# A change to a kernel

A Trainium2 kernel in raw Bass. Each change is traced through the code before it is run; then its result is given, and at the end why.

## The kernel

This version passes the check below. Parts that the changes do not touch are left out, as marked.

~~~python
from contextlib import ExitStack, contextmanager
import numpy as np
import concourse.bass as bass
from concourse import mybir
F32 = mybir.dt.float32
BF16 = mybir.dt.bfloat16
I32 = mybir.dt.int32
I16 = mybir.dt.int16
ALU = mybir.AluOpType
ACT = mybir.ActivationFunctionType
AX = mybir.AxisListType.X
ds = bass.ds
P = 128
N, E, D = 3125, 100000, 256
# ... lines 15 to 20 left out
NC = NQ * QC
ROWS = 112
GRP = NC // ROWS
R = 8
HD = 8
EPS = 1e-5
MMN = 512
WIN = 16
NW = NP // WIN
RUNS = 16
BIG = 3e38
UNIT = 256
PU = UNIT // P
PAIR = 2
NPAIR = NC // PAIR
# ... lines 36 to 41 stand in the diff
RW = D + 1 + 8
CW = 32
NCW = NP // CW
HI = 4
LO = NP // HI
HALF_LO = LO // 2
assert GRP * ROWS == NC
def tiles(eng, n, step):
    with eng.Fori(0, n // 2) as i:
        step(i * 2, 0)
        step(i * 2 + 1, 1)
    if n % 2:
        step(n - 1, 0)
def chain(eng, sem, base):
    count = [0]
    def link(ins):
        count[0] += 1
        ins.then_inc(sem, 1)
        eng.wait_ge(sem, base + count[0])
    return link
# ... lines 62 to 68 left out
    def sem(self, name):
        self.sems.append(self.nc.alloc_semaphore(name))
        return self.sems[-1]
# ... lines 72 to 83 left out
        block = self.shared
        @block.tensor
        def _(pe):
            pe.drain().then_inc(met, 1)
            pe.wait_ge(met, 3)
        @block.vector
        def _(v):
            v.drain().then_inc(met, 1)
            v.wait_ge(met, 3)
        @block.scalar
        def _(act):
            act.drain().then_inc(met, 1)
            act.wait_ge(met, 3)
# ... lines 97 to 102 left out
    def sb(self, ctx, name, shape, dt=F32):
        return ctx.enter_context(self.nc.sbuf_tensor(name, shape, dt))[(slice(None),) * len(shape)]
    def ps(self, ctx, name, shape, dt=F32):
        return ctx.enter_context(self.nc.psum_tensor(name, shape, dt))[(slice(None),) * len(shape)]
def load_inputs(g, c, targets, keys):
    nc, io = g.nc, g.io
    with ExitStack() as ctx:
# ... lines 110 to 118 left out
        lo = g.sb(ctx, "chunk_least", [P, GRP])
        hi = g.sb(ctx, "chunk_most", [P, GRP])
# ... lines 121 to 132 left out
        with nc.Block() as block:
# ... lines 134 to 164 left out
            def _(act):
                for dst, name in ((c.ident, "c_ident"), (c.nodes, "c_nodes"), (c.head32, "c_head32"),
                                  (c.winedge, "c_winedge"), (c.earlier, "c_earlier"),
                                  (c.head64, "c_head64"), (c.relation_ids, "c_types")):
                    act.dma_start(dst, io[name]).then_inc(loaded, 16)
                act.dma_start(step_of[0:ROWS, :, :, :], io["c_step"]).then_inc(loaded, 16)
            @block.gpsimd
            def _(pl):
                for t in rows.values():
                    pl.memset(t[:, :, :], -1)
                pl.memset(c.x[:, NT - 1, :], 0.0).then_inc(filled, 1)
                for k, (w, m) in enumerate(c.windows):
                    pl.wait_ge(ranged, k + 1)
                    pl.partition_all_reduce(m[:, :, :].rearrange("p a w -> p (a w)"),
                                            m[:, :, :].rearrange("p a w -> p (a w)"),
                                            P, bass.bass_isa.ReduceOp.max).then_inc(pool, 1)
# ... lines 181 to 193 left out
            def _(v):
# ... lines 195 to 198 left out
                nc.vector.tensor_copy(rows16, rows["dst"][:, :, :]).then_inc(short, 1)
# ... lines 200 to 202 left out
                nc.vector.scalar_tensor_tensor(out=keys16, in0=rowsf["dst"][:, :, :], scalar=float(R),
                                               in1=rowsf["edge_type_8"][:, :, :], op0=ALU.mult,
                                               op1=ALU.add).then_inc(short, 1)
# ... lines 206 to 219 left out
                link(nc.vector.tensor_reduce(hi[:, :], rowsf["dst"][:, :, :], AX, ALU.max))
# ... lines 221 to 223 left out
                link(nc.vector.tensor_tensor(rowsf["dst"][:, :, :], rowsf["dst"][:, :, :],
                                             rowsf["src"][:, :, :], ALU.add))
                link(nc.vector.tensor_reduce(lo[:, :], rowsf["dst"][:, :, :], AX, ALU.min))
# ... lines 227 to 298 left out
def load_bounds(eng, b, w, n=NQ, counted=2):
    first = eng.value_load(b[0:1, 0, ds(w, 1)], min_val=0, max_val=n - 2)
    end = eng.value_load(b[0:1, 1, ds(w, 1)], min_val=2, max_val=n)
    off = count_of(eng, b[0:1, counted, ds(w, 1)])
    return first, end, off
def load_spans(eng, table, w):
    span, _, b = table
    most = -(-NC // span)
    first = eng.value_load(b[0:1, 0, ds(w, 1)]).with_bounds(min_val=0, max_val=NC - 1)
    trips = eng.value_load(b[0:1, 1, ds(w, 1)]).with_bounds(min_val=1, max_val=most)
    off = count_of(eng, b[0:1, 2, ds(w, 1)]).with_bounds(min_val=1, max_val=b.shape[2] * most)
    return first, trips, off
def load_locked(eng, table, q, starts=True):
    span, _, b = table
# ... lines 313 to 315 left out
    trips = eng.value_load(b[0:1, 1, ds(q, 1)]).with_bounds(min_val=1, max_val=most)
    off = count_of(eng, b[0:1, 2, ds(q, 1)]).with_bounds(min_val=1, max_val=NW // DEEP * most)
    return firsts, trips, off
def load_steps(eng, b, n=NQ):
    return eng.value_load(b[0:1, 3, b.shape[2] - 1:b.shape[2]], min_val=2 * b.shape[2],
                          max_val=n * b.shape[2])
def count_edges(g, c, counts, cleared, staged):
    nc = g.nc
    with ExitStack() as ctx:
        hi = g.sb(ctx, "source_hi", [P, NC])
        lo = g.sb(ctx, "source_lo", [P, NC + SPAN])
# ... lines 327 to 329 left out
        zero = g.sb(ctx, "zero_columns", [P, MMN], BF16)
        out = g.sb(ctx, "counts_out", [P, 2, 2, HALF_LO])
        blank = g.sb(ctx, "blank_rows", [P, PU, D])
        acc = g.ps(ctx, "counts_acc", [P, 2, 2, MMN])
        cleared_s, blank_s = g.sem("rows_cleared"), g.sem("blank_ready")
        link_s = g.sem("count_chain")
        onehots, used = ([g.sem(f"count_onehots_{s}{k}") for k in range(2)] for s in ("ready", "used"))
        summed, evac = g.sem("count_window_summed"), g.sem("count_window_read")
        zeroed = g.sem("count_zeros_ready")
        stored = [g.sem(f"counts_stored{k}") for k in range(2)]
        with nc.Block() as block:
            @block.gpsimd
            def _(pl):
                nc.gpsimd.memset(blank, 0.0).then_inc(blank_s, 1)
                pl.wait_ge(blank_s, 1)
                for t in cleared:
                    n = t.shape[0] // UNIT
                    with pl.Fori(0, n) as i:
                        pl.dma_start(t[ds(i * UNIT, UNIT), :].rearrange("(k p) d -> p k d", p=P),
                                     blank).then_inc(cleared_s, 16)
                for j in range(MSPAN):
                    pl.dma_start(staged[:, NC + j, 0:D], blank[:, 0, :]).then_inc(cleared_s, 16)
                pl.wait_ge(cleared_s, 16 * (sum(t.shape[0] // UNIT for t in cleared) + MSPAN))
            @block.vector
            def _(v):
                link = chain(v, link_s, 0)
                nc.vector.memset(zero, 0.0).then_inc(zeroed, 1)
                nc.vector.memset(lo[:, NC:NC + SPAN], -1.0).then_inc(zeroed, 1)
                nc.vector.memset(key[:, NC:NC + SPAN], -1.0).then_inc(zeroed, 1)
                link(nc.vector.tensor_scalar(hi, c.src, float(LO), None, ALU.is_ge))
                for k in range(2, HI):
                    link(nc.vector.scalar_tensor_tensor(out=hi, in0=c.src, scalar=float(k * LO), in1=hi,
                                                        op0=ALU.is_ge, op1=ALU.add))
                link(nc.vector.scalar_tensor_tensor(out=lo[:, 0:NC], in0=hi, scalar=-float(LO), in1=c.src,
                                                    op0=ALU.mult, op1=ALU.add))
                link(nc.vector.scalar_tensor_tensor(out=key[:, 0:NC], in0=c.dst[:, 0:NC], scalar=float(HI), in1=hi,
                                                    op0=ALU.mult, op1=ALU.add))
                v.wait_ge(zeroed, 3)
                for s in used:
                    v.sem_inc(s, 1)
                def build(w, k, at, seen):
                    v.wait_ge(used[k], seen)
                    for j in range(SPAN):
                        nc.vector.tensor_scalar(oh_key[:, k, j, :], c.row_keys[:, ds(w * P, P)], key[:, ds(at + j, 1)],
                                                None, ALU.is_equal)
                        ins = nc.vector.tensor_scalar(oh_lo[:, k, j, :], c.nodes[:, 0:LO], lo[:, ds(at + j, 1)],
                                                      None, ALU.is_equal)
                    ins.then_inc(onehots[k], 1)
                def window(w, k):
                    first, trips, off = load_spans(v, c.spans[0], w)
                    with v.Fori(0, trips) as i:
                        build(w, k, (first + i * SPAN).with_bounds(min_val=0, max_val=NC - 1), off + i)
                tiles(v, NCW, window)
            @block.tensor
            def _(pe):
                pe.wait_ge(zeroed, 3)
                def add(k, seen):
# ... lines 387 to 392 left out
                    mm.then_inc(used[k], 1)
                def window(w, k):
                    first, trips, off = load_spans(pe, c.spans[0], w)
# ... lines 396 to 404 left out
                    mm.then_inc(summed, 1)
                tiles(pe, NCW, window)
            @block.scalar
            def _(act):
                act.sem_inc(evac, 2)
                for s in stored:
                    act.sem_inc(s, 16)
                def window(w, k):
                    act.wait_ge(summed, w + 1)
                    act.wait_ge(stored[k], (w - k) * 8 + 16)
                    nc.scalar.copy(out[:, k, :, :], acc[:, k, :, 0:HALF_LO]).then_inc(evac, 1)
                tiles(act, NCW, window)
            @block.sync
            def _(sp):
                def window(w, k):
                    sp.wait_ge(evac, w + 3)
                    sp.dma_start(counts[ds(w * CW, CW), :].rearrange("d (h n) -> (d h) n", n=LO),
                                 out[:, k, :, :].rearrange("p a n -> p (a n)")).then_inc(stored[k], 16)
                tiles(sp, NCW, window)
                for s in stored:
                    sp.wait_ge(s, 16 * (NCW // 2) + 16)
def statistics(g, name, src, mean, rstd):
    nc = g.nc
    with ExitStack() as ctx:
        st = g.sb(ctx, f"{name}_stats", [P, NT, 6])
        t = g.sb(ctx, f"{name}_tmp", [P, 3, NT])
        loop, link_s, var_s, root_s = (g.sem(f"{name}_{x}") for x in ("stats", "chain", "var", "root"))
        with nc.Block() as block:
            @block.vector
            def _(v):
# ... lines 435 to 450 left out
                nc.vector.reciprocal(rstd, t[:, 0, :]).then_inc(link_s, 1)
            @block.scalar
            def _(act):
                act.wait_ge(var_s, 1)
                nc.scalar.activation(t[:, 0, :], t[:, 1, :], ACT.Sqrt).then_inc(root_s, 1)
def normalize(g, name, c, src, dst, gain=None, shift=None, silu=False, add_to=None):
    nc = g.nc
    with ExitStack() as ctx:
# ... lines 459 to 463 left out
        link_s, ready, done = (g.sem(f"{name}_{x}") for x in ("nchain", "affine", "silu"))
        last = g.sem(f"{name}_written")
        at = tile_of
        links = 1 if gain is not None else 0
        links += 1 if shift is not None else 0
        with nc.Block() as block:
            @block.vector
            def _(v):
                def step(i, b):
# ... lines 473 to 485 left out
                    if shift is not None:
                        link(nc.vector.tensor_tensor(y[:, b, :], y[:, b, :], gain[:, :], ALU.mult))
                        nc.vector.tensor_tensor(y[:, b, :], y[:, b, :], shift[:, :],
                                                ALU.add).then_inc(ready, 1)
                    else:
                        nc.vector.tensor_tensor(y[:, b, :], y[:, b, :], gain[:, :],
                                                ALU.mult).then_inc(ready, 1)
                tiles(v, NT, step)
            if silu:
                @block.scalar
                def _(act):
                    act.sem_inc(done, 2)
                    def step(i, b):
                        act.wait_ge(ready, i + 1)
                        if add_to is None:
                            nc.scalar.activation(at(dst, i), y[:, b, :], ACT.Silu).then_inc(done, 1)
# ... lines 502 to 505 left out
            if add_to is not None:
                @block.gpsimd
                def _(pl):
                    pl.sem_inc(last, 2)
                    def step(i, b):
                        pl.wait_ge(done if silu else ready, i + 3 if silu else i + 1)
                        nc.gpsimd.tensor_tensor(at(add_to, i), at(add_to, i),
                                                z[:, b, :] if silu else y[:, b, :],
                                                ALU.add).then_inc(last, 1)
                    tiles(pl, NT, step)
def aggregate(g, name, c, counts, xn, wt, bias, h):
    nc = g.nc
    with ExitStack() as ctx:
# ... lines 519 to 526 left out
        agg, staged, turned, copied, projected, written, link_s = (
            g.sem(f"{name}_{x}") for x in ("agg", "stg", "trn", "cpy", "prj", "wrt", "chn"))
        with nc.Block() as block:
            @block.sync
            def _(sp):
                def step(t, b):
                    sp.wait_ge(agg, t + 1)
                    sp.dma_start(slab[:, b, :].rearrange("p (b n) -> p b n", n=P),
                                 counts[:, ds(t * P, P)].rearrange("(b p) n -> p b n", p=P)
                                 ).then_inc(loads[b], 16)
                tiles(sp, NT, step)
            @block.tensor
            def _(pe):
                for s in (agg, turned, projected):
                    pe.sem_inc(s, 2)
                def product(t, b, half):
                    pe.wait_ge(loads[b], (half + 1) * 16)
                    pe.wait_ge(staged, t + 1)
# ... lines 545 to 548 left out
                def project(t, b):
                    pe.wait_ge(staged, t + 3)
# ... lines 551 to 569 left out
            def _(v):
                v.sem_inc(staged, 2)
                v.sem_inc(written, 2)
                def mean(t, b):
# ... lines 574 to 578 left out
                    nc.vector.scalar_tensor_tensor(
                        out=st[:, b, :], in0=pa[:, b, 0:D], scalar=inv[:, b, 1:2],
                        in1=tile_of(xn, t), op0=ALU.mult, op1=ALU.add).then_inc(staged, 1)
# ... lines 582 to 593 left out
            def _(act):
                act.sem_inc(copied, 2)
                def step(t, b):
                    act.wait_ge(turned, t + 3)
                    act.wait_ge(projected, t + 1)
                    nc.scalar.copy(stT[:, b, :], pt[:, b, 0:D]).then_inc(copied, 1)
                tiles(act, NT, step)
def turn(g, name, c, src, dst=None, hidden=None, project=None):
# ... lines 602 to 605 left out
    with ExitStack() as ctx:
# ... lines 607 to 614 left out
        def place(t, n=1):
            at = (t if dst is not None else t % 4) * P
# ... lines 617 to 745 left out
            def _(act):
                for k in range(2 if softmax_of_top else 1):
                    act.wait_ge(shifted, k + 1)
                    nc.scalar.activation(p[:, :, :], p[:, :, :], ACT.Exp).then_inc(exped, 1)
def token_slots(g, name, gates, ne, total_rows, slots, shares, ranges):
# ... lines 751 to 753 left out
    with ExitStack() as ctx:
# ... lines 755 to 765 left out
        loaded, filled, masked, summed, link_s = (
# ... lines 767 to 770 left out
            def _(act):
                act.dma_start(tri, g.io["c_tri"]).then_inc(loaded, 16)
                act.dma_start(marks, g.io["c_marks"]).then_inc(loaded, 16)
            @block.gpsimd
            def _(pl):
                nc.gpsimd.memset(ones, 1.0).then_inc(filled, 1)
            @block.tensor
            def _(pe):
                pe.wait_ge(loaded, 32)
                pe.wait_ge(filled, 1)
                pe.wait_ge(masked, 1)
                for k, w in enumerate((tri, ones)):
                    mm = nc.tensor.matmul(pp[:, k, 0:NT * ne], w, mask.rearrange("p t e -> p (t e)"),
                                          start=True, stop=True)
                mm.then_inc(summed, 1)
# ... lines 786 to 846 left out
        def _(sp):
            weights.fetch(sp, 0, 0)
        @block.gpsimd
        def _(pl):
            for t in range(NT):
                for k in range(2):
                    nc.gpsimd.indirect_dma_start(rows_in, bass.IndirectOffsetOnAxis(ap=slots[:, k, t:t + 1], axis=0),
                                                 src[:, t, 0:D], None).then_inc(sent, 16)
            pl.wait_ge(sent, 32 * NT)
# ... lines 856 to 860 left out
        landed = [g.sem(f"{name}_landed{b}") for b in range(depth)]
# ... lines 862 to 864 left out
            def _(pl):
                for t in range(NT):
                    if t >= depth:
                        pl.wait_ge(added, 2 * (t - depth + 1))
                    for k in range(2):
                        nc.gpsimd.indirect_dma_start(got[:, t % depth, k, :], None, rows_out,
                                                     bass.IndirectOffsetOnAxis(ap=slots[:, k, t:t + 1], axis=0)
                                                     ).then_inc(landed[t % depth], 16)
            @block.vector
            def _(v):
                for t in range(NT):
                    v.wait_ge(landed[t % depth], 32 * (t // depth + 1))
                    for k in range(2):
                        nc.vector.scalar_tensor_tensor(out=x[:, t, :], in0=got[:, t % depth, k, :],
                                                       scalar=shares[:, k, t:t + 1], in1=x[:, t, :],
                                                       op0=ALU.mult, op1=ALU.add).then_inc(added, 1)
                        v.wait_ge(added, 2 * t + k + 1)
# ... lines 882 to 894 left out
        py = g.ps(ctx, f"{name}_py", [P, PU, MMN])
        ready, bias_in, loaded, turned, x_ready, summed, gelu_done, y_done, y_read, stored = (
            g.sem(f"{name}_{s}") for s in ("ready", "bias_in", "loaded", "turned", "x_ready", "summed", "gelu_done",
                                           "y_done", "y_read", "stored"))
# ... lines 899 to 907 left out
            def _(pl):
                nc.gpsimd.memset(ones, 1.0).then_inc(ready, 1)
# ... lines 910 to 1016 left out
        py = g.ps(ctx, f"{name}_py", [P, 4, MMN])
# ... lines 1018 to 1130 left out
        summed, reduced, ready, row = (g.sem(f"{name}_{s}") for s in ("summed", "reduced", "col", "row"))
# ... lines 1132 to 1171 left out
        staged, summed, q_out, k_exp, v_out, ctx_done, ones_in, masked, folded = (
            g.sem(f"{name}_{s}") for s in ("staged", "summed", "q_out", "k_exp", "v_out", "ctx_done",
                                           "ones", "masked", "folded"))
        with nc.Block() as block:
            @block.gpsimd
            def _(pl):
                nc.gpsimd.memset(ones, 1.0).then_inc(ones_in, 1)
                def step(t, b):
                    pl.wait_ge(summed, t + 1)
                    nc.gpsimd.tensor_copy(st[:, b, :, :], xT[:, :, ds(t * P, P)]).then_inc(staged, 1)
                tiles(pl, NT, step)
# ... lines 1183 to 1229 left out
            def _(act):
                act.sem_inc(k_exp, 2)
                def step(t, b):
                    act.wait_ge(summed, t + 3)
                    act.wait_ge(ctx_done, t + 1)
                    nc.scalar.copy(tile_of(q, t), pqk[:, b, 0:D]).then_inc(q_out, 1)
                    nc.scalar.activation(ek[:, b, :], pqk[:, b, D:2 * D], ACT.Exp).then_inc(k_exp, 1)
                tiles(act, NT, step)
# ... lines 1238 to 1260 left out
        link_s, shifted, exped = (g.sem(f"{name}_{s}") for s in ("chain", "shifted", "exped"))
# ... lines 1262 to 1265 left out
            def _(v):
                link = chain(v, link_s, 0)
                link(nc.vector.tensor_reduce(m, qh, AX, ALU.max))
                nc.vector.tensor_tensor(qh, qh, mb, ALU.subtract).then_inc(shifted, 1)
                v.wait_ge(exped, 1)
                link(nc.vector.tensor_reduce(m, qh, AX, ALU.add))
                link(nc.vector.reciprocal(m, m))
                nc.vector.scalar_tensor_tensor(out=qh, in0=qh, scalar=scale, in1=mb,
                                               op0=ALU.mult, op1=ALU.mult).then_inc(shifted, 1)
            @block.scalar
            def _(act):
                act.wait_ge(shifted, 1)
                nc.scalar.activation(q, q, ACT.Exp).then_inc(exped, 1)
# ... lines 1279 to 1284 left out
        link_s, per_head, var, root = (g.sem(f"{name}_{s}") for s in ("chain", "stats", "var", "root"))
# ... lines 1286 to 1314 left out
            def _(act):
                act.wait_ge(var, 1)
                nc.scalar.activation(t[:, 0, :], t[:, 1, :], ACT.Sqrt).then_inc(root, 1)
# ... lines 1318 to 1362 left out
            def _(pe):
                for i in range(KT):
                    for r in range(R):
                        for k in range(KT):
                            mm = nc.tensor.matmul(ps[:, i, r * 2 * HD:(r + 1) * 2 * HD],
                                                  wrel[:, r, k, i * P:(i + 1) * P], attn[:, k, :],
                                                  start=(k == 0), stop=(k == KT - 1))
                mm.then_inc(done, 1)
            @block.vector
            def _(v):
                v.wait_ge(done, 1)
                for i in range(KT):
                    for a in range(2):
                        nc.vector.tensor_copy(
                            wt[:, i, R * D + a * R * HD:R * D + (a + 1) * R * HD].rearrange("p (r h) -> p r h", h=HD),
                            ps[:, i, 0:2 * R * HD].rearrange("p (r a h) -> p r a h", a=2, h=HD)[:, :, a, :]
                        ).then_inc(read, 1)
                v.wait_ge(read, 2 * KT)
# ... lines 1381 to 1391 left out
        staged, turned, copied, summed, read_a, read_v = (
            g.sem(f"{name}_{s}") for s in ("staged", "turned", "copied", "summed", "read_a", "read_v"))
# ... lines 1394 to 1397 left out
            def _(pl):
                def step(t, b):
                    pl.wait_ge(turned, t + 1)
                    nc.gpsimd.tensor_copy(st[:, b, :], tile_of(xn, t)).then_inc(staged, 1)
                tiles(pl, NT, step)
# ... lines 1403 to 1484 left out
        link_s = g.sem(f"{name}_chain")
        with nc.Block() as block:
            @block.vector
            def _(v):
                link = chain(v, link_s, 0)
                link(nc.vector.tensor_copy(parts[:, :, 0, :], src))
                link(nc.vector.tensor_tensor(rest, src, parts[:, :, 0, :], ALU.subtract))
                link(nc.vector.tensor_copy(parts[:, :, 1, :], rest))
                link(nc.vector.tensor_tensor(rest, rest, parts[:, :, 1, :], ALU.subtract))
                link(nc.vector.tensor_copy(parts[:, :, 2, :], rest))
class TargetGather:
    def __init__(self, g, name, ctx, c, parts, cols):
        self.nc, self.c, self.parts, self.cols = g.nc, c, parts, cols
        self.oh = g.sb(ctx, f"{name}_oh", [P, QC, P], BF16)
# ... lines 1499 to 1539 left out
def gather_sources(g, name, ctx, c, block, table, staged, raw):
# ... lines 1541 to 1546 left out
    landed, kept = ([g.sem(f"{name}_{s}{b}") for b in range(deep)] for s in ("landed", "kept"))
    src_ready, taken = g.sem(f"{name}_src_ready"), g.sem(f"{name}_taken")
    @block.gpsimd
    def _(pl):
        def take(i):
            b, r = i % deep, i // deep
            pl.wait_ge(landed[b], (r + 1) * 16 * group)
            nc.gpsimd.tensor_copy(raw[:, i * group:(i + 1) * group, :], got[:, b, :, D + 1:RW]).then_inc(taken, 1)
        for i in range(count):
# ... lines 1556 to 1560 left out
            for j in range(group):
                at = i * group + j
                nc.gpsimd.indirect_dma_start(got[:, b, j, :], None, rows_of,
                                             bass.IndirectOffsetOnAxis(ap=c.row[:, at:at + 1], axis=0)
                                             ).then_inc(landed[b], 16)
# ... lines 1566 to 1570 left out
    def _(sp):
        for i in range(count):
            b, r = i % deep, i // deep
            sp.wait_ge(landed[b], (r + 1) * 16 * group)
            sp.dma_start(staged[:, i * group:(i + 1) * group, :], got[:, b, :, :]).then_inc(kept[b], 16)
        for b in range(deep):
            sp.wait_ge(kept[b], 16 * len(range(b, count, deep)))
    return src_ready
def score_edges(g, name, c, keys, near, src_ready, scores):
    nc = g.nc
    wide = KSPAN * P
    with ExitStack() as ctx:
        key = g.sb(ctx, f"{name}_key", [P, DEEP, wide], I16)
        ids = g.sb(ctx, f"{name}_ids", [P, NW])
        oh = g.sb(ctx, f"{name}_oh", [P, DEEP, wide], BF16)
# ... lines 1586 to 1589 left out
        landed = [g.sem(f"{name}_landed{k}") for k in range(DEEP)]
        onehot, rows, taken, added = (g.sem(f"{name}_{s}") for s in ("onehot", "rows", "taken", "added"))
        ids_in, cleared, leaky, final = (g.sem(f"{name}_{s}") for s in ("ids_in", "cleared", "leaky", "final"))
        with g.block() as block:
            @block.scalar
            def _(act):
                act.dma_start(ids, g.io["c_key_ids"]).then_inc(ids_in, 16)
                with act.Fori(0, NW // DEEP) as q:
                    firsts, trips, off = load_locked(act, c.spans[2], q)
                    with act.Fori(0, trips) as u:
                        for k in range(DEEP):
                            at = (firsts[k] + u * KSPAN).with_bounds(min_val=0, max_val=NC - 1)
                            act.wait_ge(onehot, (off + u) * DEEP + k + 1)
                            act.dma_start(key[:, k, :], keys[ds(at * P, wide)].rearrange("(a n) -> a n", a=1)
                                          .to_broadcast([P, wide])).then_inc(landed[k], 16)
            @block.tensor
            def _(pe):
                with pe.Fori(0, NW // DEEP) as q:
                    trips, off = load_locked(pe, c.spans[2], q, starts=False)[1:]
                    with pe.Fori(0, trips) as u:
                        pe.wait_ge(taken, off + u)
                        for k in range(DEEP):
                            pe.wait_ge(onehot, (off + u) * DEEP + DEEP + k + 1)
                            for j in range(KSPAN):
                                at = (k * KSPAN + j) * 3 * HD
# ... lines 1615 to 1619 left out
            def _(v):
# ... lines 1621 to 1626 left out
                with v.Fori(0, NW // DEEP) as q:
                    firsts, trips, off = load_locked(v, c.spans[2], q)
                    with v.Fori(0, trips) as u:
                        n = (off + u) * DEEP
                        for k in range(DEEP):
                            v.wait_ge(landed[k], (off + u) * 16)
                            nc.vector.tensor_scalar(oh[:, k, :], key[:, k, :], ids[:, ds(q * DEEP + k, 1)], None,
                                                    ALU.is_equal).then_inc(onehot, 1)
# ... lines 1635 to 1639 left out
                        for k in range(DEEP):
                            at = (firsts[k] + u * KSPAN).with_bounds(min_val=0, max_val=NC - 1)
# ... lines 1642 to 1647 left out
                real = scores[:, 0:NC, :]
                nc.vector.tensor_tensor(real, real, own[:, 0:NC, :], ALU.add).then_inc(cleared, 1)
# ... lines 1650 to 1653 left out
                nc.vector.tensor_scalar(valid, c.dst[:, tail:NC], 0.0, None, ALU.is_ge).then_inc(leaky, 1)
# ... lines 1655 to 1658 left out
def run_maxima(g, name, c, scores, targets, out):
# ... lines 1660 to 1665 left out
    with ExitStack() as ctx:
# ... lines 1667 to 1671 left out
        row = g.sb(ctx, f"{name}_row", [1, 2, RUNS, HD])
        into = g.sb(ctx, f"{name}_into", [1, RUNS, HD])
        first = g.sb(ctx, f"{name}_first", [P, 1])
# ... lines 1675 to 1678 left out
        staged, turned, spread, link_s, ends_in, row_out, into_in, col_out, scanned, back_st, back_t, back = (
            g.sem(f"{name}_{x}") for x in ("staged", "turned", "spread", "chain", "ends", "row", "into",
# ... lines 1681 to 1683 left out
        def loads(eng, k):
            for r in range(k, RUNS, 2):
                eng.dma_start(t[r * HD:(r + 1) * HD, :],
                              targets[r * length:(r + 1) * length + 2].rearrange("(a n) -> a n", a=1)
                              .to_broadcast([HD, length + 2])).then_inc(loaded[k], 16)
        with nc.Block() as block:
            @block.sync
            def _(sp):
                loads(sp, 0)
            @block.gpsimd
            def _(pl):
                def stage(i, b):
                    pl.wait_ge(turned, i + 1)
                    nc.gpsimd.tensor_copy(st[:, b, :, :].rearrange("p c (r h) -> p c r h", h=HD),
                                          by_run(scores)[:, ds(i * per, per), :, :]).then_inc(staged, 1)
# ... lines 1699 to 1707 left out
            def _(pe):
                pe.sem_inc(turned, 2)
                pe.sem_inc(back_t, 2)
                def flip(ready, read, done):
                    def step(i, b):
                        pe.wait_ge(ready, i + 1)
# ... lines 1714 to 1731 left out
            def _(act):
                loads(act, 1)
                act.sem_inc(spread, 2)
                def step(i, b):
                    act.wait_ge(turned, i + 3)
                    nc.scalar.copy(s[:, ds(i * per * P, per * P)], pt[:, b, 0:per * P]).then_inc(spread, 1)
                tiles(act, ns, step)
            @block.vector
            def _(v):
# ... lines 1741 to 1754 left out
                for k in range(2):
# ... lines 1756 to 1766 left out
                    for h in range(HD):
                        if k == 0:
                            frm, to = slice(0, RUNS - 1), slice(1, RUNS)
                        else:
                            frm, to = slice(RUNS - 1, 0, -1), slice(RUNS - 2, None, -1)
# ... lines 1772 to 1790 left out
    return eng.If(eng.value_load(c.unsorted, min_val=0, max_val=1) > 0)
def window_maxima(g, name, c, scores, flat, out):
    nc = g.nc
    half = NW // 2
    with ExitStack() as ctx:
# ... lines 1796 to 1804 left out
        with nc.Block() as block:
            @block.gpsimd
            def _(pl):
                nc.gpsimd.memset(out, 0.0).then_inc(loaded, 1)
            @block.vector
            def _(v):
                def spread(w, q, j, g0):
                    v.wait_ge(turned, g0 * PAIR + j + 1)
                    nc.vector.scalar_tensor_tensor(
# ... lines 1814 to 1817 left out
                        op0=ALU.is_equal, op1=ALU.mult).then_inc(won_s, 1)
# ... lines 1819 to 1877 left out
def greatest_by_target(g, name, c, parts, out):
    nc = g.nc
    with ExitStack() as ctx:
        tg = TargetGather(g, name, ctx, c, parts, HD)
        pgj = tg.pg[:, 0:QC * HD].rearrange("p (j n) -> p j n", j=QC)
        with nc.Block() as block:
            @block.vector
            def _(v):
                with if_unsorted(v, c):
# ... lines 1887 to 1893 left out
                    with v.Fori(0, NT) as b:
                        first, end, off = load_bounds(v, c.bounds[0], b)
                        tg.build(v, b, first, first + off)
                        with v.Fori(first + 1, end) as q:
                            tg.build(v, b, q, q + off)
                            take(q - 1, q + off)
                        take(end - 1, end + off)
            @block.tensor
            def _(pe):
                with if_unsorted(pe, c):
                    pe.sem_inc(tg.turned, 1)
                    pe.sem_inc(tg.rows, 1)
                    with pe.Fori(0, NT) as b:
                        first, end, off = load_bounds(pe, c.bounds[0], b)
                        tg.tensor_block(pe, b, first, end, off)
            @block.scalar
# ... lines 1910 to 1939 stand in the diff
                with sp.Fori(0, NT) as b:
# ... lines 1941 to 1982 stand in the diff
                    link(nc.vector.tensor_tensor(
                        res[:, k, :].rearrange("p (h d) -> p h d", h=HD),
                        acc[:, k, 0:D].rearrange("p (h d) -> p h d", h=HD),
                        den[:, k, 1, :].rearrange("p (h o) -> p h o", o=1).to_broadcast([P, HD, D // HD]),
                        ALU.mult))
                    nc.vector.tensor_tensor(tile_of(x, b), tile_of(x, b), res[:, k, :],
                                            ALU.add).then_inc(out_s, 1)
# ... lines 1990 to 2003 stand in the diff
                    nc.tensor.matmul(acc[:, k, 0:P], zero, zero, start=True, stop=False,
                                     skip_group_check=True)
                    nc.tensor.matmul(acc[:, k, P:2 * P], zero, zero, start=False, stop=False,
                                     skip_group_check=True)
# ... lines 2008 to 2018 stand in the diff
def add_into(g, name, x, y):
    done = g.sem(f"{name}_done")
    with g.block() as block:
        @block.vector
        def _(v):
            g.nc.vector.tensor_tensor(x, x, y, ALU.add).then_inc(done, 1)
            v.wait_ge(done, 1)
def load(g, name, pairs):
    with g.nc.Block() as block:
        sems = [g.sem(f"{name}_load{k}") for k in range(2)]
        @block.sync
        def _(sp):
            for dst, src in pairs[0::2]:
                sp.dma_start(dst, src).then_inc(sems[0], 16)
            sp.wait_ge(sems[0], 16 * len(pairs[0::2]))
        @block.scalar
        def _(act):
            for dst, src in pairs[1::2]:
                act.dma_start(dst, src).then_inc(sems[1], 16)
            if pairs[1::2]:
                act.wait_ge(sems[1], 16 * len(pairs[1::2]))
def over_partitions(vec):
    return vec.rearrange("(a n) -> a n", a=1).to_broadcast([P, vec.shape[0]])
def by_rows(w):
    return w.rearrange("(k p) n -> p k n", p=P)
def build_program(nc, io, out):
    g, c = Program(nc, io), Names()
    targets = nc.dram_tensor("targets", (NC * P + 2,), I16, kind="Internal").ap()
    keys = nc.dram_tensor("target_keys", ((NC + KSPAN) * P,), I16, kind="Internal").ap()
# ... lines 2048 to 2050 left out
    staged = nc.dram_tensor("edge_rows", (P, NC + MSPAN, RW), F32, kind="Internal").ap()
# ... lines 2052 to 2055 left out
    with ExitStack() as ctx:
# ... lines 2057 to 2059 left out
        c.nodes = g.sb(ctx, "node_ids", [P, NP], I16)
# ... lines 2061 to 2066 left out
        c.dst = g.sb(ctx, "dst_f", [P, NC + MSPAN])
        c.row = g.sb(ctx, "table_row", [P, NC], I32)
# ... lines 2069 to 2076 left out
        with ExitStack() as own:
# ... lines 2078 to 2084 left out
            with nc.Block() as block:
                @block.gpsimd
                def _(pl):
                    nc.gpsimd.memset(c.ones, 1.0).then_inc(filled, 1)
                    nc.gpsimd.memset(c.xn, 1.0).then_inc(filled, 1)
                    nc.gpsimd.memset(c.dst, -1.0).then_inc(filled, 1)
# ... lines 2091 to 2106 left out
                    def _(pl):
                        nc.gpsimd.memset(x1, 1.0).then_inc(filled, 1)
# ... lines 2109 to 2132 left out
        with ExitStack() as own:
# ... lines 2134 to 2148 left out
            shares = g.sb(own, "shares0", [P, 2, NT])
            ranges = g.sb(own, "ranges0", [1, 2, ne], I32)
            token_slots(g, "slot0", gates, ne, rows_in.shape[0] - UNIT, slots, shares, ranges)
            weights = WideWeights(g, "wide0", own, io["L0_ffn_W1"], io["L0_ffn_W2"], io["L0_ffn_b1_c"], 1024)
# ... lines 2153 to 2157 left out
        with ExitStack() as own:
# ... lines 2159 to 2170 left out
                    def _(v):
                        for k in range(KT):
                            for a in range(2):
                                nc.vector.tensor_scalar(attn[:, k, a * HD:(a + 1) * HD], mask[:, k, :],
                                                        acol[:, k, a:a + 1], None, ALU.mult)
# ... lines 2176 to 2183 left out
            weights = g.sb(own, "scores", [P, NC + MSPAN, HD])
            scores = weights[:, 0:NC, :]
            g.end_of_stage()
            with ExitStack() as inner:
# ... lines 2188 to 2194 left out
                load(g, "mix1", [(wkv[:, :, 0:D], by_rows(io["L1_mix_wk_t"])), (wkv[:, :, D:2 * D], by_rows(io["L1_mix_wv_t"])),
                                 (wq, by_rows(io["L1_mix_wq"])), (wo, by_rows(io["L1_mix_wo_t"])),
                                 (bo, over_partitions(io["L1_mix_bo"]))] +
                     [(t[:, (a * 4 + k) * 64:(a * 4 + k + 1) * 64], over_partitions(io[f"L1_mix_ln_{n}_{s}"]))
                      for t, s in ((gain, "g"), (shift, "b")) for a, n in enumerate(("k", "v")) for k in range(4)])
                with g.sharing() as block:
                    src_ready = gather_sources(g, "srcs", inner, c, block, table, staged, scores)
# ... lines 2202 to 2209 left out
                        add_into(g, "addmix", c.x, h)
                    score_edges(g, "sco", c, keys, near, src_ready, weights)
            g.end_of_stage()
            greatest = g.sb(own, "greatest", [P, NC, HD])
            run_maxima(g, "runs", c, scores, targets, greatest)
            g.end_of_stage()
            with ExitStack() as inner:
                node_max = g.sb(inner, "node_max", [P, NT, HD])
                window_maxima(g, "win", c, scores, max_rows, node_max)
                parts = g.sb(inner, "maxp_parts", [P, NT, 3, HD], BF16)
                split_exactly(g, "maxp", parts, node_max)
# ... lines 2221 to 2228 stand in the diff
            logits = g.sb(own, "logits1", [P, NT, ne])
            gates = g.sb(own, "gates1", [P, NT, ne])
            w1 = g.sb(own, "rw1", [P, KT, P])
            b1 = g.sb(own, "rb1", [P, 1])
            w2 = g.sb(own, "rw2", [P, ne])
            b2 = g.sb(own, "rb2", [P, ne])
            xT = g.sb(own, "xT2", [P, KT, NP])
            load(g, "moe1", [(w1, by_rows(io["L1_ffn_router_w1"])),
                             (b1, io["L1_ffn_router_b1"].rearrange("(p o) -> p o", o=1)),
                             (w2, io["L1_ffn_router_w2"]), (b2, over_partitions(io["L1_ffn_router_b2"]))])
            normalize(g, "ln4", c, c.x, c.xn)
            turn(g, "route1", c, c.xn, dst=xT, hidden=(w1, b1), project=(w2, ne, b2, logits))
# ... lines 2241 to 2244 left out
        with nc.Block() as block:
            @block.sync
            def _(sp):
                sp.dma_start(out[0:(NT - 1) * P, :].rearrange("(t p) d -> p t d", p=P),
                             c.x[:, 0:NT - 1, :]).then_inc(done, 16)
                sp.dma_start(out[(NT - 1) * P:N, :], c.x[0:LAST, NT - 1, :]).then_inc(done, 16)
                sp.wait_ge(done, 32)
class Names:
    pass
def constants():
    f = np.float32
    step = np.zeros((ROWS, 5, 2, GRP), f)
    for k, (size, n) in enumerate(((QC, NQ), (PAIR, NPAIR), (1, NC), (1, NC), (1, NC))):
# ... lines 2258 to 2290 left out
def kernel(**inputs):
# ... lines 2292 to 2304 left out
    io = {n: nc.dram_tensor(n, a.shape, _mybir.dt.from_np(a.dtype), kind="ExternalInput").ap()
# ... lines 2306 to 2310 left out
~~~

## The check

Each version is built for the chip and then run in the instruction-level simulator with its race detector on. The run must end, and the outputs must be finite and agree with the reference within bounds. A version can fail by a data race, a semaphore race, a deadlock, NaN or inf, wrong values, a read of memory that it has not written, or a refusal by the build. The simulator fills memory that was never written with NaN and refuses most reads of bytes that still belong to an earlier tile.

## Change 1, to the kernel above

~~~diff
--- before.py
+++ after.py
@@ -36,6 +36,7 @@
 HALF = NT // 2
 SPAN = 9
 MSPAN = 17
+MPART = 4
 KSPAN = 5
 GROUP = 7
 DEEP = 4
@@ -1910,30 +1911,24 @@
             def _(act):
                 with if_unsorted(act, c):
                     tg.scalar_steps(act)
-def edge_weights(g, name, scores, greatest):
-    nc = g.nc
-    less = g.sem(f"{name}_less")
-    with nc.Block() as block:
-        @block.vector
-        def _(v):
-            nc.vector.tensor_tensor(scores, scores, greatest, ALU.subtract).then_inc(less, 1)
-        @block.scalar
-        def _(act):
-            act.wait_ge(less, 1)
-            nc.scalar.activation(scores, scores, ACT.Exp).then_inc(less, 1)
-def weighted_messages(g, name, c, staged, weights, x):
-    nc = g.nc
+def weighted_messages(g, name, c, staged, scores, greatest, x):
+    nc = g.nc
+    parts = [(j, min(j + MPART, MSPAN)) for j in range(0, MSPAN - MPART + 1, MPART)]
+    parts[-1] = (parts[-1][0], MSPAN)
+    np_ = len(parts)
     with ExitStack() as ctx:
-        row = g.sb(ctx, f"{name}_row", [P, MSPAN, D])
+        row = g.sb(ctx, f"{name}_row", [P, MSPAN, RW])
         msg = g.sb(ctx, f"{name}_msg", [P, MSPAN, D + HD])
+        to = g.sb(ctx, f"{name}_to", [P, MSPAN])
+        mine = g.sb(ctx, f"{name}_mine", [P, P], I16)
         oh = g.sb(ctx, f"{name}_oh", [P, MSPAN, P])
         zero = g.sb(ctx, f"{name}_zero", [P, P])
         den = g.sb(ctx, f"{name}_den", [P, 2, 2, HD])
         res = g.sb(ctx, f"{name}_res", [P, 2, D])
         acc = g.ps(ctx, f"{name}_acc", [P, 2, MMN])
-        landed = [g.sem(f"{name}_landed{j}") for j in range(MSPAN)]
-        weighed, shares, used, summed, out_s, link_s, zeroed = (
-            g.sem(f"{name}_{s}") for s in ("weighed", "shares", "used", "summed", "out", "chain", "zeroed"))
+        landed = [g.sem(f"{name}_landed{q}") for q in range(np_)]
+        weighed, shares, used, summed, out_s, link_s, ready = (
+            g.sem(f"{name}_{s}") for s in ("weighed", "shares", "used", "summed", "out", "chain", "ready"))
         with nc.Block() as block:
             @block.sync
             def _(sp):
@@ -1941,42 +1936,42 @@
                     first, trips, off = load_spans(sp, c.spans[1], b)
                     with sp.Fori(0, trips) as i:
                         at = (first + i * MSPAN).with_bounds(min_val=0, max_val=NC - 1)
-                        for j in range(MSPAN):
-                            sp.wait_ge(weighed, (off + i) * MSPAN + j + 1)
-                            sp.dma_start(row[:, j, :], staged[:, ds(at + j, 1), 0:D].rearrange("p c d -> p (c d)")
-                                         ).then_inc(landed[j], 16)
+                        for q, (lo, hi) in enumerate(parts):
+                            sp.wait_ge(weighed, (off + i) * np_ + q + 1)
+                            sp.dma_start(row[:, lo:hi, :], staged[:, ds(at + lo, hi - lo), :]).then_inc(landed[q], 16)
             @block.scalar
             def _(act):
-                act.sem_inc(shares, MSPAN)
-                act.wait_ge(zeroed, 2)
+                act.sem_inc(shares, np_)
+                act.wait_ge(ready, 3)
                 with act.Fori(0, NT) as b:
                     first, trips, off = load_spans(act, c.spans[1], b)
                     with act.Fori(0, trips) as i:
                         at = (first + i * MSPAN).with_bounds(min_val=0, max_val=NC - 1)
-                        for j in range(MSPAN):
-                            act.wait_ge(used, (off + i) * MSPAN + j + 1)
-                            nc.scalar.copy(msg[:, j, D:D + HD], weights[:, ds(at + j, 1), :].rearrange("p a h -> p (a h)")
-                                           ).then_inc(shares, 1)
+                        for q, (lo, hi) in enumerate(parts):
+                            act.wait_ge(used, (off + i) * np_ + q + 1)
+                            nc.scalar.activation(msg[:, lo:hi, D:D + HD], scores[:, ds(at + lo, hi - lo), :], ACT.Exp)
+                            nc.scalar.copy(to[:, lo:hi], c.dst[:, ds(at + lo, hi - lo)]).then_inc(shares, 1)
             @block.vector
             def _(v):
-                v.sem_inc(weighed, 2 * MSPAN)
-                nc.vector.memset(weights[:, NC:NC + MSPAN, :], 0.0).then_inc(zeroed, 1)
-                nc.vector.memset(zero, 0.0).then_inc(zeroed, 1)
-                v.wait_ge(zeroed, 2)
-                def visit(b, at, n):
-                    for j in range(MSPAN):
-                        v.wait_ge(used, n * MSPAN + j + 1)
-                        nc.vector.tensor_scalar(oh[:, j, :], c.nodes[:, ds(b * P, P)],
-                                                c.dst[:, ds(at + j, 1)], None, ALU.is_equal)
-                        w = weights[:, ds(at + j, 1), :].rearrange("p a h -> p (a h)")
-                        v.wait_ge(landed[j], n * 16)
+                v.sem_inc(weighed, 2 * np_)
+                nc.vector.memset(zero, 0.0).then_inc(ready, 1)
+                nc.vector.memset(scores[:, NC:NC + MSPAN, :], 0.0).then_inc(ready, 1)
+                real = scores[:, 0:NC, :]
+                nc.vector.tensor_tensor(real, real, greatest, ALU.subtract).then_inc(ready, 1)
+                def visit(n):
+                    for q, (lo, hi) in enumerate(parts):
+                        v.wait_ge(shares, n * np_ + q + 1)
+                        for j in range(lo, hi):
+                            nc.vector.tensor_scalar(oh[:, j, :], mine, to[:, j:j + 1], None, ALU.is_equal)
+                        v.wait_ge(landed[q], n * 16)
                         nc.vector.tensor_tensor(
-                            msg[:, j, 0:D].rearrange("p (h d) -> p h d", h=HD),
-                            row[:, j, :].rearrange("p (h d) -> p h d", h=HD),
-                            w.rearrange("p (h o) -> p h o", o=1).to_broadcast([P, HD, D // HD]),
+                            msg[:, lo:hi, 0:D].rearrange("p c (h d) -> p c h d", h=HD),
+                            row[:, lo:hi, 0:D].rearrange("p c (h d) -> p c h d", h=HD),
+                            msg[:, lo:hi, D:D + HD].rearrange("p c (h o) -> p c h o", o=1)
+                            .to_broadcast([P, hi - lo, HD, D // HD]),
                             ALU.mult).then_inc(weighed, 1)
                 def result(b, k):
-                    link = chain(v, link_s, b * 3)
+                    link = chain(v, link_s, b * 4 + 1)
                     v.wait_ge(summed, b + 1)
                     link(nc.vector.tensor_scalar(den[:, k, 0, :], acc[:, k, D:D + HD], 1e-12, None, ALU.add))
                     link(nc.vector.reciprocal(den[:, k, 1, :], den[:, k, 0, :]))
@@ -1990,14 +1985,16 @@
                 v.sem_inc(out_s, 2)
                 def block_of(b, k):
                     first, trips, off = load_spans(v, c.spans[1], b)
+                    nc.vector.tensor_copy(mine, c.nodes[:, ds(b * P, P)]).then_inc(link_s, 1)
+                    v.wait_ge(link_s, b * 4 + 1)
                     with v.Fori(0, trips) as i:
-                        visit(b, (first + i * MSPAN).with_bounds(min_val=0, max_val=NC - 1), off + i)
+                        visit(off + i)
                     result(b, k)
                 tiles(v, NT, block_of)
             @block.tensor
             def _(pe):
-                pe.sem_inc(used, 2 * MSPAN)
-                pe.wait_ge(zeroed, 2)
+                pe.sem_inc(used, 2 * np_)
+                pe.wait_ge(ready, 1)
                 def block_of(b, k):
                     first, trips, off = load_spans(pe, c.spans[1], b)
                     pe.wait_ge(out_s, b + 1)
@@ -2008,11 +2005,12 @@
                     nc.tensor.matmul(acc[:, k, 2 * P:2 * P + HD], zero, zero[:, 0:HD], start=False,
                                      stop=False, skip_group_check=True)
                     with pe.Fori(0, trips) as i:
-                        for j in range(MSPAN):
-                            pe.wait_ge(shares, (off + i) * MSPAN + j + 1)
-                            pe.wait_ge(weighed, (off + i) * MSPAN + MSPAN + j + 1)
-                            nc.tensor.matmul(acc[:, k, 0:D + HD], oh[:, j, :], msg[:, j, :], start=False,
-                                             stop=False, skip_group_check=True).then_inc(used, 1)
+                        for q, (lo, hi) in enumerate(parts):
+                            pe.wait_ge(weighed, (off + i) * np_ + np_ + q + 1)
+                            for j in range(lo, hi):
+                                mm = nc.tensor.matmul(acc[:, k, 0:D + HD], oh[:, j, :], msg[:, j, :], start=False,
+                                                      stop=False, skip_group_check=True)
+                            mm.then_inc(used, 1)
                     nc.tensor.matmul(acc[:, k, 0:HD], zero, zero[:, 0:HD], start=False, stop=True,
                                      skip_group_check=True).then_inc(summed, 1)
                 tiles(pe, NT, block_of)
@@ -2221,8 +2219,7 @@
                 g.end_of_stage()
                 greatest_by_target(g, "gmax", c, parts, greatest)
                 g.end_of_stage()
-            edge_weights(g, "ew", scores, greatest)
-            weighted_messages(g, "msg", c, staged, weights, c.x)
+            weighted_messages(g, "msg", c, staged, weights, greatest, c.x)
         g.end_of_stage()
         with ExitStack() as own:
             ne = 6
~~~

### Trace

1. The diff, hunk by hunk.
 - Constants: `MPART = 4`.
 - `edge_weights` is removed, with its semaphore and both instructions.
 - `weighted_messages` takes `scores, greatest`. `row` widens from D to RW, `to` and `mine` are new, `landed` shrinks to `np_` semaphores, and `zeroed` becomes `ready`.
 - sp: one DMA per part, all RW columns of `staged`.
 - act: Exp into `msg[..., D:D+HD]` and a copy of `c.dst` into `to`.
 - v: the subtraction moves in. One-hots come from `mine` and `to`, with one multiply per part.
 - `link_s` goes from three to four counts per block.
 - pe: one wait and one increment per part, with `ready` at 1.
 - Call site: `weights, greatest` are passed and the `edge_weights` call goes.

2. Parts. `range(0, 14, 4)` gives 0, 4, 8, 12. The list is (0,4), (4,8), (8,12), (12,16), and the last is replaced by (12,17). So `np_` is 4 and all 17 columns are covered once.

3. Starting values. `load_spans` bounds `off` with `min_val=1`; taken at that least value, the first trip has n = 1.
 - act: `act.wait_ge(used, 4+q+1)` asks 5..8, and `pe.sem_inc(used, 8)` meets it.
 - `shares` starts at 4, and part 0 raises it to 5. v asks `n * np_ + q + 1` = 5.
 - sp asks `weighed` 5..8, and v pre-adds 8. `landed[q]` reaches 16 and v asks 16.
 - After the multiply `weighed` is 9. pe asks 4+4+0+1 = 9.
 - pe raises `used` to 9 per part. At n = 2, act asks 9 for part 0 and sp asks `weighed` 9.
 Every count matches, and n = 30 shifts each by 4 per trip or 16 per landing. At the last trip no engine asks more than the others give. There is no cycle: act depends on the previous trip's pe, v on act and sp, and pe on v.

4. Does v overwrite `oh[:, j, :]` while pe still reads it, now that v's own wait on `used` is gone? v waits on `shares`, which act raises only after its wait on `used`, which pe raises on the part's last matmul. The Trainium skill's TensorE page has matmuls start and complete in program order, so that increment covers the part's earlier matmuls. The same chain protects `msg[:, :, 0:D]`.

5. Does act overwrite `to` or the weight columns while v reads them? Both v reads precede the multiply's `weighed`, pe waits for it before the matmuls, and act waits for the resulting `used`. For `row`, sp waits on `weighed` directly, and that increment sits on the multiply that reads `row`.

6. The Exp carries no increment; the copy after it does. ACT is a strict FIFO in the skill, and its queue is the only writer of both. v waits on the later instruction's completion. The base also puts a single increment on the last of several instructions, as in `ins.then_inc(onehots[k], 1)` after 2 · SPAN = 18 one-hots. FIFO execution closes this as far as the printed facts go.

7. `ready`. v raises it by the zero memset, then the tail memset, then the subtraction. pe asks 1, needing only `zero`, which is the first in v's queue. act asks 3, needing tail and difference. The subtraction touches 0:NC and the memset NC:NC+17, so they are disjoint. No v instruction reads `scores` afterwards. `greatest` and `scores` come from stages closed by `g.end_of_stage()`.

8. `link_s`. Block b: the `mine` copy makes 4b+1 and v waits for 4b+1. `result` has base 4b+1 and three links, making 4b+4. Block b+1 begins at 4b+5 = 4(b+1)+1. The first one-hot therefore reads a finished `mine`. The earlier block's one-hots finished before `summed` let `result` run, so rewriting `mine` is safe.

9. Tail values. The tail weight was 0 and is now exp(0) = 1. The row's first D columns there are zeroed by `staged[:, NC + j, 0:D]`, so the product is 0. `c.dst` tail is −1 from the memset, so `oh` is 0 and the denominator gains 0. Values elsewhere are exp(score − greatest), as before.

10. Operands. The multiply has three free dimensions; the weight view steps 264, 1 and 0 elements. All inputs start at partition 0. `s3s3d3_tt` has 3-D patterns, and by the SBUF page partitions are carried apart from the step/count pairs. `mine` is I16 as `c.nodes` was, and `to` is fp32 as `c.dst` was. Bounds: at most NC−1 + 17 = NC+16, inside NC+17 for `staged`, `scores` and `c.dst`. SBUF grows by 17·9·4 + 17·4 + 128·2 = 936 bytes per partition, which is small.

11. Who writes all RW = 265 columns of `staged` that the new DMA reads? For columns up to NC−1, `gather_sources` stores `got[:, b, :, :]`, full width. For NC..NC+16 the only printed writer is `count_edges`, which covers `0:D`. Elements 256..264 of those rows have no printed writer. The old DMA read `0:D`; the new one reads `:`. This does not close.

12. Is such a row reached? NC = 7·112 = 784 from `GRP * ROWS == NC`, if GRP is 7 as 100000 edges need. For unordered targets the bound in `load_spans` allows a block up to 47 trips, 799 columns, which would overrun. For ordered targets, which `if_unsorted` and spans of 17 (two make 34 against about 33 columns per block) suggest, the last block starts near edge 3072·32 = 98304, column 768. One trip from 768 reads column 784, the first tail row; from 767 it stops at 783. The input order and the table code are not printed, so this is near even.

13. Does the stray data matter? `row[:, :, D:RW]` is read by nothing: the multiply uses `row[:, lo:hi, 0:D]` and pe reads `msg`. So values cannot be poisoned. Only a refusal of the DMA read itself would fail the version, and whether a plain copy of NaN fill is refused is not shown by any line.

14. Weighing. Synchronisation, values, shapes and space all close. The one live fault is the read of tail columns 256..264 of `staged`, conditional on an overrun and on the simulator objecting to a copy whose bytes are unused. It would show as a read of unwritten memory. The forecast leans to a pass. The riskiest new access among those that close is v's write of `oh` without its own `used` wait, closed by `act.wait_ge(used, (off + i) * np_ + q + 1)` ahead of `shares`.

Verdict before the run: it passes the check (chance of passing: 62 in 100).

### Result

The version produced NaN or inf.

~~~text
NonfiniteError: edge_rows has 1152 nan elements, 0.6792452830188679%
~~~

## Trying a fix

Step 11 found it. One read of part (12, 17) is 128 · 5 · 265 = 169600 elements of `edge_rows`; 1152 = 128 · 9 of them, 0.679 percent, are columns 256 to 264 of one tail row. Clearing the tail at full RW keeps the whole-row load.

~~~diff
--- before.py
+++ after.py
@@ -350,5 +350,6 @@
                                      blank).then_inc(cleared_s, 16)
                 for j in range(MSPAN):
-                    pl.dma_start(staged[:, NC + j, 0:D], blank[:, 0, :]).then_inc(cleared_s, 16)
+                    pl.dma_start(staged[:, NC + j, :],
+                                 blank.rearrange("p k d -> p (k d)")[:, 0:RW]).then_inc(cleared_s, 16)
                 pl.wait_ge(cleared_s, 16 * (sum(t.shape[0] // UNIT for t in cleared) + MSPAN))
             @block.vector
~~~

Each tail row now gets all 265 columns from zeros, since `blank` holds 2 · 256 = 512 elements per partition. The number of DMAs and the wait on `cleared_s` stay as they were, and no space is added. The message came from a read that reached the tail, so most trips had probably run cleanly. What remains is a late fault that the NaN hid, or a refusal of the flattened view; both look unlikely. Chance of passing: 91 in 100.

The patched version passed the check.

The run confirms that writing the tail rows over all RW columns clears the fault, and that the flattened view of `blank` is accepted; the patched version was not run on a chip. It is a cure: the read now meets written zeros. No order is added, and nothing of the change is given up. That most trips had already run cleanly remains a guess.

## Why change 1 failed

The deciding rule comes from the message and the check's NaN fill: a DMA's source is checked for NaN as it is read, whether or not the value is used later. The passing kernel was protected because its load of `staged` took only `0:D`, the same width that the clearing in `count_edges` wrote.

On a chip nothing would be harmed by this: the multiply reads `row[:, lo:hi, 0:D]` and the matmul reads `msg`, so the nine stray columns go nowhere.

The trace in hindsight. Step 11 found the unwritten columns, and step 12 even named the read from 768 that touches one padding column. The wrong turn is the end of step 13, "whether a plain copy of NaN fill is refused is not shown by any line", after which step 14 leaned to a pass and expected a read of unwritten memory if anything failed. The check printed beforehand fails a version for NaN and for a read of memory that it has not written, and unwritten memory is filled with NaN, so a DMA source holding it was enough ground to expect a failure once the tail is reached. The step's other claim, that only a refusal of the read itself could fail the version, holds. Step 12's near even was fair on the printed lines; the run shows that the tail is reached.

Step 6 takes ScalarE's strict FIFO as completion order for the Exp, which carries no increment, and leans on the base's `ins.then_inc(onehots[k], 1)`. The skill pages state a FIFO queue. The patched version keeps those lines, which pass in the simulator and settle nothing about a chip.

To carry over. When a load is widened from part of a row to the whole row, check that every row it can reach, padding included, is written over the new width, even where the added columns are never used, since this check rejects NaN in the DMA's source.
